# A change to a kernel

A Trainium2 kernel in Tile. Each change is traced through the code before it is run; then its result is given, and at the end why.

## The inputs

From the reference program:

~~~python
kernel_name = 'mk_adj_preln_d2_adj_256_8bd7a6'
def setup_inputs(seed: int = 0):
    np.random.seed(seed)
    _w = jnp.asarray
    def _rec_inputs():
        import jax
        import jax.numpy as jnp
        _gk = jax.random.key(seed)
        x = -0.0002928 + 1 * jax.random.normal(jax.random.fold_in(_gk, 1), (16, 1024, 256), jnp.float32)
        _a = jax.random.bernoulli(jax.random.fold_in(_gk, 2), 0.00390625, (1024, 1024))
        _a = jnp.logical_or(_a, jnp.swapaxes(_a, -1, -2))
        _a = jnp.logical_or(_a, jnp.eye(1024, dtype=bool))
        _af = _a.astype(jnp.float32)
        _af = _af * jax.random.uniform(jax.random.fold_in(_gk, 3), (1024, 1024), jnp.float32, 0.05, 5.06092)
        adj = _af
        return x, adj
    x, adj = _rec_inputs()
    def _L0_gnn_setup():
        import jax, jax.numpy as jnp
        import numpy as np
        HEADS = 4
        key = jax.random.key(seed)
        k1, k2, k3 = jax.random.split(key, 3)
        B, N, C = (16, 1024, 256)
        x = jax.random.normal(k1, (B, N, C), dtype=jnp.float32)
        para = jnp.ones((1, C, 32, 32), dtype=jnp.float32)
        adj = jax.random.normal(k2, (N, N), dtype=jnp.float32)
        kv_w = jax.random.normal(k3, (C, 2 * C), dtype=jnp.float32) * 0.02
        return {'x': x, 'para': para, 'adj': adj, 'kv_w': kv_w}
    _L0_gnn_all = _L0_gnn_setup()
    _L0_gnn_in = {k: v for k, v in _L0_gnn_all.items() if k in ('para', 'kv_w', )}
    del _L0_gnn_all
    def _L1_gnn_setup():
        import jax, jax.numpy as jnp
        import numpy as np
        EPS = 1e-05
        def _batchnorm(x, gamma, beta):
            mu = jnp.mean(x, axis=0)
            var = jnp.var(x, axis=0)
            return (x - mu) * jax.lax.rsqrt(var + EPS) * gamma + beta
        key = jax.random.key(seed)
        ks = jax.random.split(key, 4)
        b, n, d, h, o = (32, 2048, 256, 512, 256)
        features = jax.random.normal(ks[0], (b, n, d), dtype=jnp.float32)
        A = jax.random.uniform(ks[1], (n, n), dtype=jnp.float32)
        lim1 = float(np.sqrt(6.0 / (d + h)))
        W1 = jax.random.uniform(ks[2], (h, d), minval=-lim1, maxval=lim1, dtype=jnp.float32)
        b1 = jnp.zeros((h,), jnp.float32)
        lim2 = float(np.sqrt(6.0 / (h + o)))
        W2 = jax.random.uniform(ks[3], (o, h), minval=-lim2, maxval=lim2, dtype=jnp.float32)
        b2 = jnp.zeros((o,), jnp.float32)
        g1 = jnp.ones((h,), jnp.float32)
        be1 = jnp.zeros((h,), jnp.float32)
        g2 = jnp.ones((o,), jnp.float32)
        be2 = jnp.zeros((o,), jnp.float32)
        return {'features': features, 'A': A, 'W1': W1, 'b1': b1, 'g1': g1, 'be1': be1, 'W2': W2, 'b2': b2, 'g2': g2, 'be2': be2}
    _L1_gnn_all = _L1_gnn_setup()
    _L1_gnn_in = {k: v for k, v in _L1_gnn_all.items() if k in ('W1', 'b1', 'g1', 'be1', 'W2', 'b2', 'g2', 'be2', )}
    del _L1_gnn_all
    return {
        "x": x,
        "adj": adj,
        "L0_gnn_para": _L0_gnn_in["para"],
        "L0_gnn_kv_w": _L0_gnn_in["kv_w"],
        "L1_gnn_W1": _L1_gnn_in["W1"],
        "L1_gnn_b1": _L1_gnn_in["b1"],
        "L1_gnn_g1": _L1_gnn_in["g1"],
        "L1_gnn_be1": _L1_gnn_in["be1"],
        "L1_gnn_W2": _L1_gnn_in["W2"],
        "L1_gnn_b2": _L1_gnn_in["b2"],
        "L1_gnn_g2": _L1_gnn_in["g2"],
        "L1_gnn_be2": _L1_gnn_in["be2"],
    }
~~~

## The kernel

This version passes the check below.

~~~python
import math
from contextlib import ExitStack
import concourse.bass as bass
import concourse.tile as tile
from concourse import mybir
from concourse._compat import with_exitstack
from concourse.masks import make_identity
F32 = mybir.dt.float32
AF = mybir.ActivationFunctionType
ALU = mybir.AluOpType
AX = mybir.AxisListType
PSUM = bass.MemoryType.PSUM
DRAM = bass.MemoryType.DRAM
P = 128
HEADS = 4
EPS = 1e-5
@with_exitstack
def gnn_two_layers_kernel(
    ctx: ExitStack,
    tc: tile.TileContext,
    x: bass.AP,
    adj: bass.AP,
    adj_t: bass.AP,
    para: bass.AP,
    kv_w: bass.AP,
    w1_t: bass.AP,
    w2_t: bass.AP,
    vecs: bass.AP,
    out: bass.AP,
):
    nc = tc.nc
    B, N, C = x.shape
    H1 = w1_t.shape[1]
    NT = N // P
    CC = C // P
    HC = H1 // P
    HD = C // HEADS
    FB = 512
    NH = N // FB
    TH = 2
    NP = NT // TH
    HW = P // 2
    NG = NT // 2
    SCALE = (1.0 + 1e-06) / (math.sqrt(HD) + 1e-06)
    const = ctx.enter_context(tc.tile_pool(name="const", bufs=1))
    dram = ctx.enter_context(tc.tile_pool(name="dram", bufs=1, space=DRAM))
    ident = const.tile([P, P], F32, name="ident")
    make_identity(nc, ident)
    neg_half = const.tile([P, NT], F32, name="neg_half")
    nc.gpsimd.memset(neg_half, -0.5)
    vec = const.tile([P, 18], F32, name="vec")
    nc.sync.dma_start(out=vec, in_=vecs)
    b1, g1, be1 = (vec[:, i * HC : (i + 1) * HC] for i in range(3))
    b2, g2, be2 = (vec[:, 3 * HC + i * CC : 3 * HC + (i + 1) * CC] for i in range(3))
    stats1 = const.tile([P, HC, B * NH, 6], F32, name="stats1")
    stats2 = const.tile([P, CC, B * NH, 6], F32, name="stats2")
    x1_d = [dram.tile([P, NT, C], F32, name=f"x1_d{b}") for b in range(B)]
    aht_d = dram.tile([NH, NP, P, TH, FB], F32, name="aht_d")
    y1_d = [dram.tile([P, HC, FB], F32, name=f"y1_d{i}") for i in range(B * NH)]
    UNITS = B * CC * NH
    seen = const.tile([P, UNITS, FB // P, 2], F32, name="seen")
    ones = const.tile([P, 1], F32, name="ones")
    nc.gpsimd.memset(ones, 1.0)
    def rsqrt(dst, src, add, tmp):
        nc.gpsimd.tensor_scalar_add(tmp, src, add)
        nc.gpsimd.tensor_tensor(dst, tmp, neg_half[:, : dst.shape[1]], op=ALU.pow)
    def layers(shifted):
        kind = "s" if shifted else "f"
        st = ExitStack()
        big = st.enter_context(tc.tile_pool(name=f"big_{kind}", bufs=1))
        p1 = st.enter_context(tc.tile_pool(name=f"p1_{kind}", bufs=1))
        p2 = st.enter_context(tc.tile_pool(name=f"p2_{kind}", bufs=2))
        p3 = st.enter_context(tc.tile_pool(name=f"p3_{kind}", bufs=3))
        p4 = st.enter_context(tc.tile_pool(name=f"p4_{kind}", bufs=4))
        p5 = st.enter_context(tc.tile_pool(name=f"p5_{kind}", bufs=5))
        ps_sc = st.enter_context(tc.tile_pool(name=f"ps_sc_{kind}", bufs=2, space=PSUM))
        ps_o = st.enter_context(tc.tile_pool(name=f"ps_o_{kind}", bufs=1, space=PSUM))
        ps_t = st.enter_context(tc.tile_pool(name=f"ps_t_{kind}", bufs=1, space=PSUM))
        ps_mm = st.enter_context(tc.tile_pool(name=f"ps_mm_{kind}", bufs=2, space=PSUM))
        xs, hs, hts, ats, qs, ks, vs = {}, {}, {}, {}, {}, {}, {}
        csums, cbcs, weighted = {}, {}, {}
        complete = set()
        def bank(name):
            return ps_mm.tile([P, FB], F32, tag="mm", name=name)
        def product(dst, left, right, start, stop):
            for e in range(2):
                r = slice(e * HW, (e + 1) * HW)
                nc.tensor.matmul(dst[r], left[:, r], right, start=start, stop=stop)
        def load_x(b):
            xs[b] = p3.tile([P, NT, C], F32, tag="x", name=f"x_{b}")
            for half in range(2):
                t = slice(half * NT // 2, (half + 1) * NT // 2)
                nc.sync.dma_start(
                    out=xs[b][:, t], in_=x[b].rearrange("(t p) c -> p t c", p=P)[:, t]
                )
        def load_adj(q, th, name):
            t = p4.tile([P, TH, FB], F32, tag="adj", name=name)
            nc.sync.dma_start(
                out=t,
                in_=adj[th * TH * P : (th + 1) * TH * P, q * FB : (q + 1) * FB].rearrange(
                    "(t p) m -> p t m", p=P
                ),
            )
            return t
        load_x(0)
        kvw = big.tile([P, CC, 2 * C], F32, name="kvw")
        nc.sync.dma_start(out=kvw, in_=kv_w.rearrange("(k p) j -> p k j", p=P))
        para_sb = big.tile([P, CC, N], F32, name="para_sb")
        nc.sync.dma_start(out=para_sb, in_=para.rearrange("(k p) n -> p k n", p=P))
        w1 = big.tile([P, CC, H1], F32, name="w1")
        rows = big.tile([P, NH, NT], F32, name="rows")
        def broadcast_row(dst, col, name):
            for g in range(NT // 4):
                cb = p2.tile([P, 4, P], F32, tag="cb", name=f"cb_{name}_{g}")
                nc.vector.tensor_copy(
                    cb, col[:, 4 * g : 4 * g + 4].unsqueeze(2).to_broadcast([P, 4, P])
                )
                pt = bank(f"cbp_{name}_{g}")
                for j in range(4):
                    nc.tensor.transpose(pt[:, j * P : (j + 1) * P], cb[:, j, :], ident)
                nc.scalar.copy(dst[:, g * FB : (g + 1) * FB], pt)
                yield 0.5
        def load_adj_t(t, name):
            tile_ = p4.tile([P, N], F32, tag="adj", name=f"{name}_{t}")
            nc.sync.dma_start(out=tile_, in_=adj_t[t * P : (t + 1) * P, :])
            return tile_
        deg_sm = big.tile([P, 6, NT], F32, name="deg")
        row, diag, col, deg, tmp_deg, dinv = (deg_sm[:, i, :] for i in range(6))
        def degrees():
            nc.sync.dma_start(out=w1, in_=w1_t.rearrange("(k p) j -> p k j", p=P))
            nc.vector.tensor_reduce(row, rows.rearrange("p q t -> p t q"), AX.X, ALU.add)
            for t in range(NT):
                a = load_adj_t(t, "at1")
                db = p2.tile([P, P], F32, tag="cb", name=f"db_{t}")
                nc.vector.tensor_mul(db, a[:, t * P : (t + 1) * P], ident)
                nc.vector.tensor_reduce(diag[:, t : t + 1], db, AX.X, ALU.add)
                nc.vector.tensor_reduce(col[:, t : t + 1], a, AX.X, ALU.add)
                yield 0.0
            nc.vector.tensor_add(deg, col, row)
            nc.vector.tensor_sub(deg, deg, diag)
            rsqrt(dinv, deg, 1.0, tmp_deg)
            yield 0.0
        def graph():
            dbc = p1.tile([P, N], F32, tag="cbc", name="dbc")
            yield from broadcast_row(dbc, dinv, "deg")
            for t in range(NT):
                a = load_adj_t(t, "at2")
                blk = a[:, t * P : (t + 1) * P]
                nc.vector.tensor_add(blk, blk, ident)
                nc.vector.scalar_tensor_tensor(
                    a, a, dinv[:, t : t + 1], dbc, op0=ALU.mult, op1=ALU.mult
                )
                for g in range(NH):
                    nc.gpsimd.dma_start(
                        out=aht_d[g, t // TH, :, t % TH, :], in_=a[:, g * FB : (g + 1) * FB]
                    )
                yield 0.0
        def norm_relu(b, first):
            tag = "a" if first else "b"
            src = xs[b]
            st6 = p2.tile([P, NT, 6], F32, tag="st6", name=f"st6_{tag}_{b}")
            mv = p2.tile([P, NT, 2], F32, tag="mv", name=f"mv_{tag}_{b}")
            sm = p2.tile([P, 3, NT], F32, tag="lnsm", name=f"lnsm_{tag}_{b}")
            if first:
                csums[b] = p2.tile([P, NT], F32, tag="csum", name=f"csum_{b}")
            h = p2.tile([P, NT, C], F32, tag="h", name=f"h_{tag}_{b}")
            hs[tag, b] = h
            for half in range(2):
                ts = range(half * NT // 2, (half + 1) * NT // 2)
                sl = slice(ts[0], ts[-1] + 1)
                rstd, shift, tmp = (sm[:, i, sl] for i in range(3))
                for t in ts:
                    nc.vector.bn_stats(st6[:, t, :], src[:, t, :])
                    nc.vector.bn_aggr(mv[:, t, :], st6[:, t, :])
                rsqrt(rstd, mv[:, sl, 1], EPS, tmp)
                nc.vector.scalar_tensor_tensor(
                    shift, mv[:, sl, 0], -1.0, rstd, op0=ALU.mult, op1=ALU.mult
                )
                for t in ts:
                    nc.scalar.activation(
                        h[:, t, :],
                        src[:, t, :],
                        AF.Relu,
                        bias=sm[:, 1, t : t + 1],
                        scale=sm[:, 0, t : t + 1],
                        accum_out=csums[b][:, t : t + 1] if first else None,
                    )
                yield 0.0
        def transposed(b):
            h = hs["a", b]
            hts[b] = []
            for k in range(CC):
                ht = p3.tile([P, N], F32, tag="ht", name=f"ht_{b}_{k}")
                hts[b].append(ht)
                for g in range(NH):
                    pt = bank(f"htp_{b}_{k}_{g}")
                    for j in range(FB // P):
                        t = g * (FB // P) + j
                        nc.tensor.transpose(
                            pt[:, j * P : (j + 1) * P], h[:, t, k * P : (k + 1) * P], ident
                        )
                    copy = nc.scalar.copy if g else nc.vector.tensor_copy
                    copy(ht[:, g * FB : (g + 1) * FB], pt)
                    yield 0.5
        def weights(b, upto):
            csum, cbc = csums[b], cbcs[b]
            made = weighted.setdefault(b, [])
            while len(made) <= min(upto, NH * NP - 1):
                q, th = divmod(len(made), NP)
                a = load_adj(q, th, f"adj_{b}_{q}_{th}")
                w = p3.tile([P, TH, FB], F32, tag="w", name=f"w_{b}_{q}_{th}")
                if b == 0:
                    nc.vector.tensor_reduce(
                        rows[:, q, th * TH : (th + 1) * TH], a, AX.X, ALU.add
                    )
                for t in range(TH):
                    nc.scalar.activation(
                        w[:, t, :],
                        cbc[:, q * FB : (q + 1) * FB],
                        AF.Abs,
                        bias=csum[:, th * TH + t : th * TH + t + 1],
                        scale=-1.0,
                    )
                nc.scalar.activation(w, w, AF.Tanh, scale=-0.5 / C)
                nc.vector.scalar_tensor_tensor(w, w, 1.0, a, op0=ALU.add, op1=ALU.mult)
                made.append(w)
        def differences(b):
            cbcs[b] = p1.tile([P, N], F32, tag="cbc", name=f"cbc_{b}")
            yield from broadcast_row(cbcs[b], csums[b], f"c{b}")
            weights(b, 2)
        def queries(b):
            h = hs["a", b]
            qs[b] = [p4.tile([P, N], F32, tag="q", name=f"q_{b}_{k}") for k in range(CC)]
            for q in range(NH):
                cols = slice(q * FB, (q + 1) * FB)
                pgs = [bank(f"pg_{b}_{q}_{k}") for k in range(CC)]
                for th in range(NP):
                    i = q * NP + th
                    weights(b, i + 2)
                    for k in range(CC):
                        for j in range(TH):
                            t = th * TH + j
                            product(
                                pgs[k],
                                h[:, t, k * P : (k + 1) * P],
                                weighted[b][i][:, j, :],
                                t == 0,
                                t == NT - 1,
                            )
                        if th == NP - 1:
                            dst = qs[b][k][:, cols]
                            nc.vector.tensor_mul(dst, pgs[k], para_sb[:, k, cols])
                            nc.scalar.activation(dst, dst, AF.Relu, scale=SCALE)
                        yield 1.71
        def keys_values(b):
            ht = hts[b]
            ks[b] = [p4.tile([P, N], F32, tag="k", name=f"k_{b}_{k}") for k in range(CC)]
            for j in range(CC):
                for g in range(NH):
                    cols = slice(g * FB, (g + 1) * FB)
                    pk = bank(f"pk_{b}_{j}_{g}")
                    for k in range(CC):
                        product(
                            pk, kvw[:, k, j * P : (j + 1) * P], ht[k][:, cols], k == 0, k == CC - 1
                        )
                    nc.scalar.copy(ks[b][j][:, cols], pk)
                    yield 1.71
            vs[b] = [p4.tile([P, NT, P], F32, tag="v", name=f"v_{b}_{k}") for k in range(CC)]
            for g in range(NT // 2):
                pv = bank(f"pv_{b}_{g}").rearrange("p (j c) -> p j c", j=2)
                for j in range(2):
                    t = 2 * g + j
                    for k in range(CC):
                        product(
                            pv[:, j, :],
                            ht[k][:, t * P : (t + 1) * P],
                            kvw[:, k, C : 2 * C],
                            k == 0,
                            k == CC - 1,
                        )
                for k in range(CC):
                    nc.vector.tensor_copy(
                        vs[b][k][:, 2 * g : 2 * g + 2, :], pv[:, :, k * P : (k + 1) * P]
                    )
                yield 1.71
        def aggregate(b):
            h = hs["b", b]
            pieces = []
            def load(upto):
                while len(pieces) <= min(upto, NH * NP - 1):
                    g, th = divmod(len(pieces), NP)
                    a = p4.tile([P, TH, FB], F32, tag="adj", name=f"aht_{b}_{g}_{th}")
                    nc.sync.dma_start(out=a, in_=aht_d[g, th])
                    pieces.append(a)
            ats[b] = []
            for g in range(NH):
                at = p3.tile([P, CC, FB], F32, tag="ht", name=f"at_{b}_{g}")
                ats[b].append(at)
                pas = [bank(f"pa_{b}_{g}_{k}") for k in range(CC)]
                for th in range(NP):
                    i = g * NP + th
                    load(i + 2)
                    for k in range(CC):
                        for j in range(TH):
                            t = th * TH + j
                            product(
                                pas[k],
                                h[:, t, k * P : (k + 1) * P],
                                pieces[i][:, j, :],
                                t == 0,
                                t == NT - 1,
                            )
                        if th == NP - 1:
                            nc.vector.tensor_copy(at[:, k, :], pas[k])
                        yield 1.71
        def hidden(b):
            at = ats[b]
            parts = [(g, j) for g in range(NH) for j in range(HC)]
            if b == B - 1:
                parts.sort(key=lambda part: part[1])
            for g, j in parts:
                i = b * NH + g
                py = bank(f"py_{i}_{j}")
                for k in range(CC):
                    product(
                        py, w1[:, k, j * P : (j + 1) * P], at[g][:, k, :], k == 0, k == CC - 1
                    )
                y = p2.tile([P, FB], F32, tag="y", name=f"y_{i}_{j}")
                nc.scalar.activation(y, py, AF.Identity, bias=b1[:, j : j + 1])
                nc.vector.bn_stats(stats1[:, j, i, :], y)
                nc.gpsimd.dma_start(out=y1_d[i][:, j, :], in_=y)
                yield 1.71
        def normed(b):
            halves = norm_relu(b, False)
            for half in range(2):
                while (b, half) not in complete:
                    yield 0.1
                yield from halves if half else [next(halves)]
            nc.gpsimd.dma_start(out=x1_d[b], in_=xs[b])
        def load_and_norm(b):
            load_x(b)
            yield 0.0
            yield from norm_relu(b, True)
        def weave(main, *sides):
            side = (piece for part in sides for piece in part)
            for cost in main:
                yield cost + next(side, 0.0)
            yield from side
        def background(b):
            nothing = iter(())
            more = b + 1 < B
            if b == 0:
                yield from weave(queries(1), degrees())
                yield from weave(keys_values(1), graph())
                yield from load_and_norm(2)
            else:
                if more:
                    yield from weave(queries(b + 1), normed(b - 1))
                    yield from keys_values(b + 1)
                else:
                    yield from normed(b - 1)
                yield from weave(
                    aggregate(b - 1), load_and_norm(b + 2) if b + 2 < B else nothing
                )
            products = hidden(b - 1) if b > 0 else nothing
            for _ in range(HC):
                if b > 0:
                    yield next(products)
            if b + 2 < B:
                yield from differences(b + 2)
                yield from transposed(b + 2)
            yield from products
        def run(*parts):
            for part in parts:
                for _ in part:
                    pass
        def shifted_attention(b):
            for hd in range(HEADS):
                k, e = divmod(hd, 2)
                r = slice(e * HD, (e + 1) * HD)
                for t in range(NT):
                    name = f"{b}_{hd}_{t}"
                    sc = ps_sc.tile([P, N], F32, tag="sc", name=f"sc_{name}")
                    for g in range(NH):
                        nc.tensor.matmul(
                            sc[:, g * FB : (g + 1) * FB],
                            qs[b][k][r, t * P : (t + 1) * P],
                            ks[b][k][r, g * FB : (g + 1) * FB],
                            start=True,
                            stop=True,
                        )
                    sm = p2.tile([P, 3], F32, tag="smx", name=f"smx_{name}")
                    nc.vector.tensor_reduce(sm[:, 0:1], sc, AX.X, ALU.max, negate=True)
                    pr = p5.tile([P, N], F32, tag="p", name=f"p_{name}")
                    nc.scalar.activation(
                        pr, sc, AF.Exp, bias=sm[:, 0:1], accum_out=sm[:, 1:2]
                    )
                    nc.vector.reciprocal(sm[:, 2:3], sm[:, 1:2])
                    pt = p5.tile([P, N], F32, tag="p", name=f"pt_{name}")
                    for g in range(NH):
                        tp = bank(f"tp_{name}_{g}")
                        for j in range(FB // P):
                            m = g * (FB // P) + j
                            nc.tensor.transpose(
                                tp[:, j * P : (j + 1) * P], pr[:, m * P : (m + 1) * P], ident
                            )
                        nc.scalar.copy(pt[:, g * FB : (g + 1) * FB], tp)
                    po = bank(f"po_{name}")
                    for m in range(NT):
                        nc.tensor.matmul(
                            po[:, :HD],
                            pt[:, m * P : (m + 1) * P],
                            vs[b][k][:, m, r],
                            start=(m == 0),
                            stop=(m == NT - 1),
                        )
                    dst = xs[b][:, t, hd * HD : (hd + 1) * HD]
                    nc.vector.scalar_tensor_tensor(
                        dst, po[:, :HD], sm[:, 2:3], dst, op0=ALU.mult, op1=ALU.add
                    )
        def scores(b, k, f, g):
            made = []
            for m in (2 * g, 2 * g + 1):
                sc = ps_sc.tile([P, 2, FB], F32, tag="sc", name=f"sc_{b}_{k}_{f}_{m}")
                for e in range(2):
                    r = slice(e * HD, (e + 1) * HD)
                    nc.tensor.matmul(
                        sc[:, e, :],
                        ks[b][k][r, m * P : (m + 1) * P],
                        qs[b][k][r, f * FB : (f + 1) * FB],
                        start=True,
                        stop=True,
                    )
                pr = p5.tile([P, 2, FB], F32, tag="p", name=f"p_{b}_{k}_{f}_{m}")
                nc.scalar.activation(pr, sc, AF.Exp)
                made.append(pr)
            return made
        class Unit:
            def __init__(self, b, k, f):
                self.at = (b, k, f)
                self.name = f"{b}_{k}_{f}"
                self.acc = None
            def add(self, pr):
                if self.acc is None:
                    self.acc = p2.tile([P, 2, FB], F32, tag="acc", name=f"acc_{self.name}")
                    self.held = pr
                elif self.held is not None:
                    nc.vector.tensor_add(self.acc, self.held, pr)
                    self.held = None
                else:
                    nc.vector.tensor_add(self.acc, self.acc, pr)
            def values(self, g, prs):
                b, k, f = self.at
                if g == 0:
                    self.o = ps_o.tile([P, FB], F32, tag="o", name=f"o_{self.name}")
                for i, pr in enumerate(prs):
                    m = 2 * g + i
                    for e in range(2):
                        r = slice(e * HD, (e + 1) * HD)
                        nc.tensor.matmul(
                            self.o[r, :],
                            vs[b][k][:, m, r],
                            pr[:, e, :],
                            start=(m == 0),
                            stop=(m == NT - 1),
                        )
                if g == NG - 1:
                    self.os = p2.tile([P, FB], F32, tag="os", name=f"os_{self.name}")
                    nc.scalar.copy(self.os, self.o)
            def finish(self):
                b, k, f = self.at
                J = FB // P
                sums = ps_o.tile([P, J, 2], F32, tag="o", name=f"sums_{self.name}")
                for j in range(J):
                    for e in range(2):
                        nc.tensor.matmul(
                            sums[:, j, e : e + 1],
                            self.acc[:, e, j * P : (j + 1) * P],
                            ones,
                            start=True,
                            stop=True,
                        )
                inv = seen[:, (b * CC + k) * NH + f]
                nc.vector.reciprocal(inv, sums)
                pt = ps_t.tile([P, FB], F32, tag="ot", name=f"ot_{self.name}")
                for j in range(J):
                    nc.tensor.transpose(
                        pt[:, j * P : (j + 1) * P], self.os[:, j * P : (j + 1) * P], ident
                    )
                nc.vector.tensor_mul(
                    self.os.rearrange("p (j e c) -> p j e c", e=2, c=HD),
                    pt.rearrange("p (j e c) -> p j e c", e=2, c=HD),
                    inv.unsqueeze(3).to_broadcast([P, J, 2, HD]),
                )
                dst = xs[b][:, f * J : (f + 1) * J, k * P : (k + 1) * P]
                nc.vector.tensor_add(dst, self.os.rearrange("p (j c) -> p j c", c=P), dst)
                if k == CC - 1:
                    complete.add((b, f))
        def attention():
            units = [Unit(b, k, f) for b in range(B) for k in range(CC) for f in range(NH)]
            steps = [(u, g) for u in units for g in range(NG)]
            per_graph = CC * NH * NG
            before = ended = None
            bg, done, total = iter(()), 0.0, 0.0
            for s in range(len(steps) + 2):
                adds = []
                if s < len(steps):
                    unit, g = steps[s]
                    b = unit.at[0]
                    if s % per_graph == 0:
                        run(bg)
                        bg, done = background(b), 0.0
                        total = 41.0 * (b + 1 < B) + 41.0 * (b > 0) + 3.0 * (b + 2 < B)
                        total -= 12.0 * (b == B - 1)
                    made = scores(*unit.at, g)
                    adds = list(made)
                    due = total * (s % per_graph + 1) / per_graph
                else:
                    due += 3.0
                if ended is not None:
                    ended.finish()
                    if (B - 1, ended.at[2]) in complete:
                        yield
                ended = None
                if before is not None:
                    (last, g_last), prs = before
                    last.values(g_last, prs)
                    if g_last == NG - 1:
                        ended = last
                while done < due:
                    cost = next(bg, None)
                    if adds:
                        unit.add(adds.pop(0))
                    if cost is None:
                        break
                    done += cost
                for pr in adds:
                    unit.add(pr)
                before = (steps[s], made) if s < len(steps) else None
            run(bg)
        with st:
            if shifted:
                for b in range(B):
                    if b == 0:
                        run(norm_relu(0, True))
                    else:
                        run(load_and_norm(b))
                    run(differences(b), transposed(b), queries(b))
                    if b == 0:
                        run(degrees(), graph())
                    run(keys_values(b))
                    shifted_attention(b)
                    complete.update((b, half) for half in range(2))
                    run(normed(b), aggregate(b), hidden(b))
            else:
                with tc.manual_schedule(engines={mybir.EngineType.PE}):
                    run(norm_relu(0, True), differences(0), transposed(0), keys_values(0))
                    run(weave(queries(0), load_and_norm(1)), differences(1), transposed(1))
                    end = normed(B - 1)
                    for _ in attention():
                        next(end)
                    run(end, aggregate(B - 1), hidden(B - 1))
    def second(kind, midway=None):
        st = ExitStack()
        wp = st.enter_context(tc.tile_pool(name=f"wp_{kind}", bufs=1))
        yp = st.enter_context(tc.tile_pool(name=f"yp_{kind}", bufs=1))
        xp = st.enter_context(tc.tile_pool(name=f"xp_{kind}", bufs=5))
        io = st.enter_context(tc.tile_pool(name=f"io_{kind}", bufs=3))
        ps = st.enter_context(tc.tile_pool(name=f"ps_{kind}", bufs=4, space=PSUM))
        def affine(stats, gamma, beta, n, name):
            mv = wp.tile([P, n, 2], F32, name=f"mv_{name}")
            sm = wp.tile([P, 4, n], F32, name=f"sm_{name}")
            for j in range(n):
                nc.vector.bn_aggr(mv[:, j, :], stats[:, j].rearrange("p a s -> p (a s)"))
            s, sh, rstd, tmp = (sm[:, i, :] for i in range(4))
            rsqrt(rstd, mv[:, :, 1], EPS, tmp)
            nc.vector.tensor_mul(s, rstd, gamma)
            nc.vector.tensor_mul(sh, mv[:, :, 0], s)
            nc.vector.tensor_sub(sh, beta, sh)
            return s, sh
        xos = []
        def load_x1():
            b = len(xos)
            pool, tag = (xp, "xo") if b % 8 < 5 else (io, "yin")
            xo = pool.tile([P, NT, C], F32, tag=tag, name=f"xo_{kind}_{b}")
            nc.sync.dma_start(out=xo, in_=x1_d[b])
            xos.append(xo)
        with st:
            w2 = wp.tile([P, HC, C], F32, name="w2")
            nc.sync.dma_start(out=w2, in_=w2_t.rearrange("(k p) c -> p k c", p=P))
            s1, sh1 = affine(stats1, g1, be1, HC, "1")
            y2 = [yp.tile([P, CC, N], F32, name=f"y2_{kind}_{b}") for b in range(B)]
            for i in range(B * NH):
                b, g = divmod(i, NH)
                y = io.tile([P, HC, FB], F32, tag="yin", name=f"yin_{kind}_{i}")
                nc.sync.dma_start(out=y, in_=y1_d[i])
                for j in range(HC):
                    nc.scalar.activation(
                        y[:, j, :],
                        y[:, j, :],
                        AF.Relu,
                        bias=sh1[:, j : j + 1],
                        scale=s1[:, j : j + 1],
                    )
                for k in range(CC):
                    pz = ps.tile([P, FB], F32, tag="pz", name=f"pz_{kind}_{i}_{k}")
                    for j in range(HC):
                        nc.tensor.matmul(
                            pz,
                            w2[:, j, k * P : (k + 1) * P],
                            y[:, j, :],
                            start=(j == 0),
                            stop=(j == HC - 1),
                        )
                    dst = y2[b][:, k, g * FB : (g + 1) * FB]
                    nc.vector.tensor_scalar_add(dst, pz, b2[:, k : k + 1])
                    nc.vector.bn_stats(stats2[:, k, i, :], dst)
                if i % 4 == 3 and len(xos) < 5:
                    load_x1()
                if i == B * NH // 2 and midway is not None:
                    midway(ps.tile([P, FB], F32, tag="pz", name=f"good_{kind}")[:, 0:1])
            s2, sh2 = affine(stats2, g2, be2, CC, "2")
            for b in range(B):
                while len(xos) < min(b + 8, B):
                    load_x1()
                xo = xos[b]
                for k in range(CC):
                    nc.scalar.activation(
                        y2[b][:, k, :],
                        y2[b][:, k, :],
                        AF.Identity,
                        bias=sh2[:, k : k + 1],
                        scale=s2[:, k : k + 1],
                    )
                for g in range(NT // 2):
                    pt = ps.tile([P, 2, C], F32, tag="pz", name=f"pt_{kind}_{b}_{g}")
                    for j in range(2):
                        t = 2 * g + j
                        for k in range(CC):
                            nc.tensor.transpose(
                                pt[:, j, k * P : (k + 1) * P],
                                y2[b][:, k, t * P : (t + 1) * P],
                                ident,
                            )
                    dst = xo[:, 2 * g : 2 * g + 2, :]
                    nc.vector.tensor_add(dst, pt, dst)
                nc.gpsimd.dma_start(out=out[b].rearrange("(t p) c -> p t c", p=P), in_=xo)
    fp = ctx.enter_context(tc.tile_pool(name="fp", bufs=1))
    bad = fp.tile([1, 1], mybir.dt.int32, name="bad")
    def flag(good):
        ext = fp.tile([P, 4], F32, name="ext")
        flat = seen.rearrange("p u j e -> p (u j e)")
        nc.vector.tensor_reduce(ext[:, 0:1], flat, AX.X, ALU.max)
        nc.vector.tensor_reduce(ext[:, 1:2], flat, AX.X, ALU.min)
        nc.vector.tensor_scalar(ext[:, 0:1], ext[:, 0:1], 1e25, None, op0=ALU.is_le)
        nc.vector.tensor_scalar(ext[:, 1:2], ext[:, 1:2], 1e-30, None, op0=ALU.is_ge)
        nc.vector.tensor_mul(ext[:, 2:3], ext[:, 0:1], ext[:, 1:2])
        nc.tensor.matmul(good[0:1, :], ext[:, 2:3], ones, start=True, stop=True)
        nc.vector.tensor_scalar(bad, good[0:1, :], -1.0, float(P), op0=ALU.mult, op1=ALU.add)
    layers(False)
    second("f", flag)
    again = nc.values_load(bad[0:1, 0:1], min_val=0, max_val=P)
    with tc.If(again > 0):
        layers(True)
        second("s")
def kernel(**inputs):
    import numpy as _np
    import concourse.bacc as _bacc
    from concourse.bass_utils import run_bass_kernel_spmd as _run
    a = {k: _np.asarray(v) for k, v in inputs.items()}
    B, N, C = a["x"].shape
    def columns(v):
        return v.reshape(-1, P).T
    arrays = {
        "x": a["x"],
        "adj": a["adj"],
        "adj_t": a["adj"].T,
        "para": a["L0_gnn_para"].reshape(C, N),
        "kv_w": a["L0_gnn_kv_w"],
        "w1_t": a["L1_gnn_W1"].T,
        "w2_t": a["L1_gnn_W2"].T,
        "vecs": _np.concatenate(
            [columns(a["L1_gnn_" + n]) for n in ("b1", "g1", "be1", "b2", "g2", "be2")], axis=1
        ),
    }
    arrays = {f"in_{k}_dram": _np.ascontiguousarray(v) for k, v in arrays.items()}
    nc = _bacc.Bacc("TRN2", target_bir_lowering=False, num_devices=1)
    args = [
        nc.dram_tensor(k, v.shape, mybir.dt.from_np(v.dtype), kind="ExternalInput").ap()
        for k, v in arrays.items()
    ]
    args.append(nc.dram_tensor("out_0_dram", (B, N, C), F32, kind="ExternalOutput").ap())
    with tile.TileContext(nc) as tc:
        gnn_two_layers_kernel(tc, *args)
    r = _run(nc, [arrays], core_ids=[0])
    return r.results[0]["out_0_dram"]
~~~

## The check

Each version is built for the chip and then run in the instruction-level simulator with its race detector on. The run must end, and the outputs must be finite and agree with the reference within bounds. A version can fail by a data race, a semaphore race, a deadlock, NaN or inf, wrong values, a read of memory that it has not written, or a refusal by the build. The simulator fills memory that was never written with NaN and refuses most reads of bytes that still belong to an earlier tile. Tile gives a tile its slot at its first write; tiles of one tag take their slots in the order in which the code first writes them, while other ready work may be reordered; a deadlock over slots is found when the kernel is built.

## Change 1, to the kernel above

~~~diff
--- before.py
+++ after.py
@@ -1,5 +1,6 @@
 import math
 from contextlib import ExitStack
+from itertools import chain
 import concourse.bass as bass
 import concourse.tile as tile
 from concourse import mybir
@@ -58,8 +59,8 @@
     aht_d = dram.tile([NH, NP, P, TH, FB], F32, name="aht_d")
     y1_d = [dram.tile([P, HC, FB], F32, name=f"y1_d{i}") for i in range(B * NH)]
     UNITS = B * CC * NH
-    seen = const.tile([P, UNITS, FB // P, 2], F32, name="seen")
-    ones = const.tile([P, 1], F32, name="ones")
+    seen = const.tile([P, 2, UNITS], F32, name="seen")
+    ones = const.tile([P, HD], F32, name="ones")
     nc.gpsimd.memset(ones, 1.0)
     def rsqrt(dst, src, add, tmp):
         nc.gpsimd.tensor_scalar_add(tmp, src, add)
@@ -186,6 +187,7 @@
                         accum_out=csums[b][:, t : t + 1] if first else None,
                     )
                 yield 0.0
+        TOP = -1.0
         def transposed(b):
             h = hs["a", b]
             hts[b] = []
@@ -199,8 +201,7 @@
                         nc.tensor.transpose(
                             pt[:, j * P : (j + 1) * P], h[:, t, k * P : (k + 1) * P], ident
                         )
-                    copy = nc.scalar.copy if g else nc.vector.tensor_copy
-                    copy(ht[:, g * FB : (g + 1) * FB], pt)
+                    nc.vector.tensor_copy(ht[:, g * FB : (g + 1) * FB], pt)
                     yield 0.5
         def weights(b, upto):
             csum, cbc = csums[b], cbcs[b]
@@ -208,7 +209,7 @@
             while len(made) <= min(upto, NH * NP - 1):
                 q, th = divmod(len(made), NP)
                 a = load_adj(q, th, f"adj_{b}_{q}_{th}")
-                w = p3.tile([P, TH, FB], F32, tag="w", name=f"w_{b}_{q}_{th}")
+                w = p4.tile([P, TH, FB], F32, tag="w", name=f"w_{b}_{q}_{th}")
                 if b == 0:
                     nc.vector.tensor_reduce(
                         rows[:, q, th * TH : (th + 1) * TH], a, AX.X, ALU.add
@@ -227,7 +228,6 @@
         def differences(b):
             cbcs[b] = p1.tile([P, N], F32, tag="cbc", name=f"cbc_{b}")
             yield from broadcast_row(cbcs[b], csums[b], f"c{b}")
-            weights(b, 2)
         def queries(b):
             h = hs["a", b]
             qs[b] = [p4.tile([P, N], F32, tag="q", name=f"q_{b}_{k}") for k in range(CC)]
@@ -236,7 +236,7 @@
                 pgs = [bank(f"pg_{b}_{q}_{k}") for k in range(CC)]
                 for th in range(NP):
                     i = q * NP + th
-                    weights(b, i + 2)
+                    weights(b, i + 3)
                     for k in range(CC):
                         for j in range(TH):
                             t = th * TH + j
@@ -317,7 +317,7 @@
             at = ats[b]
             parts = [(g, j) for g in range(NH) for j in range(HC)]
             if b == B - 1:
-                parts.sort(key=lambda part: part[1])
+                parts.sort(key=lambda part: part[1] + 1.5 * part[0])
             for g, j in parts:
                 i = b * NH + g
                 py = bank(f"py_{i}_{j}")
@@ -325,7 +325,7 @@
                     product(
                         py, w1[:, k, j * P : (j + 1) * P], at[g][:, k, :], k == 0, k == CC - 1
                     )
-                y = p2.tile([P, FB], F32, tag="y", name=f"y_{i}_{j}")
+                y = p4.tile([P, FB], F32, tag="y", name=f"y_{i}_{j}")
                 nc.scalar.activation(y, py, AF.Identity, bias=b1[:, j : j + 1])
                 nc.vector.bn_stats(stats1[:, j, i, :], y)
                 nc.gpsimd.dma_start(out=y1_d[i][:, j, :], in_=y)
@@ -363,12 +363,17 @@
                     aggregate(b - 1), load_and_norm(b + 2) if b + 2 < B else nothing
                 )
             products = hidden(b - 1) if b > 0 else nothing
-            for _ in range(HC):
-                if b > 0:
+            if b > 0:
+                for _ in range(HC):
                     yield next(products)
             if b + 2 < B:
-                yield from differences(b + 2)
-                yield from transposed(b + 2)
+                made = chain(differences(b + 2), transposed(b + 2))
+                for i in range(3):
+                    yield TOP
+                    yield next(made) + next(made)
+                    if i == 0:
+                        weights(b + 2, 2)
+                    yield from (cost for _, cost in zip(range(2 if i == 0 else 1), products))
             yield from products
         def run(*parts):
             for part in parts:
@@ -467,33 +472,32 @@
                 if g == NG - 1:
                     self.os = p2.tile([P, FB], F32, tag="os", name=f"os_{self.name}")
                     nc.scalar.copy(self.os, self.o)
+            def divide(self):
+                b, k, f = self.at
+                self.pt = ps_t.tile([P, FB], F32, tag="t", name=f"sums_{self.name}")
+                for e in range(2):
+                    r = slice(e * HD, (e + 1) * HD)
+                    nc.tensor.matmul(
+                        self.pt[r, :], ones, self.acc[:, e, :], start=True, stop=True
+                    )
+                inv = p1.tile([P, FB], F32, tag="inv", name=f"inv_{self.name}")
+                for j in range(FB // P):
+                    c = slice(j * P, (j + 1) * P)
+                    nc.vector.reciprocal(inv[:, c], self.pt[:, c])
+                nc.vector.tensor_mul(self.os, self.os, inv)
+                u = (b * CC + k) * NH + f
+                nc.vector.tensor_reduce(seen[:, 0, u : u + 1], inv, AX.X, ALU.max)
+                nc.vector.tensor_reduce(seen[:, 1, u : u + 1], inv, AX.X, ALU.min)
             def finish(self):
                 b, k, f = self.at
                 J = FB // P
-                sums = ps_o.tile([P, J, 2], F32, tag="o", name=f"sums_{self.name}")
-                for j in range(J):
-                    for e in range(2):
-                        nc.tensor.matmul(
-                            sums[:, j, e : e + 1],
-                            self.acc[:, e, j * P : (j + 1) * P],
-                            ones,
-                            start=True,
-                            stop=True,
-                        )
-                inv = seen[:, (b * CC + k) * NH + f]
-                nc.vector.reciprocal(inv, sums)
-                pt = ps_t.tile([P, FB], F32, tag="ot", name=f"ot_{self.name}")
+                pt = ps_t.tile([P, FB], F32, tag="t", name=f"ot_{self.name}")
                 for j in range(J):
                     nc.tensor.transpose(
                         pt[:, j * P : (j + 1) * P], self.os[:, j * P : (j + 1) * P], ident
                     )
-                nc.vector.tensor_mul(
-                    self.os.rearrange("p (j e c) -> p j e c", e=2, c=HD),
-                    pt.rearrange("p (j e c) -> p j e c", e=2, c=HD),
-                    inv.unsqueeze(3).to_broadcast([P, J, 2, HD]),
-                )
                 dst = xs[b][:, f * J : (f + 1) * J, k * P : (k + 1) * P]
-                nc.vector.tensor_add(dst, self.os.rearrange("p (j c) -> p j c", c=P), dst)
+                nc.vector.tensor_add(dst, pt.rearrange("p (j c) -> p j c", c=P), dst)
                 if k == CC - 1:
                     complete.add((b, f))
         def attention():
@@ -501,7 +505,7 @@
             steps = [(u, g) for u in units for g in range(NG)]
             per_graph = CC * NH * NG
             before = ended = None
-            bg, done, total = iter(()), 0.0, 0.0
+            bg, done, total, top = iter(()), 0.0, 0.0, False
             for s in range(len(steps) + 2):
                 adds = []
                 if s < len(steps):
@@ -509,6 +513,7 @@
                     b = unit.at[0]
                     if s % per_graph == 0:
                         run(bg)
+                        top = False
                         bg, done = background(b), 0.0
                         total = 41.0 * (b + 1 < B) + 41.0 * (b > 0) + 3.0 * (b + 2 < B)
                         total -= 12.0 * (b == B - 1)
@@ -522,18 +527,25 @@
                     if (B - 1, ended.at[2]) in complete:
                         yield
                 ended = None
+                if top:
+                    done += next(bg)
+                    top = False
                 if before is not None:
                     (last, g_last), prs = before
                     last.values(g_last, prs)
                     if g_last == NG - 1:
+                        last.divide()
                         ended = last
-                while done < due:
+                while done < due and not top:
                     cost = next(bg, None)
                     if adds:
                         unit.add(adds.pop(0))
                     if cost is None:
                         break
-                    done += cost
+                    if cost == TOP:
+                        top = True
+                    else:
+                        done += cost
                 for pr in adds:
                     unit.add(pr)
                 before = (steps[s], made) if s < len(steps) else None
@@ -545,7 +557,8 @@
                         run(norm_relu(0, True))
                     else:
                         run(load_and_norm(b))
-                    run(differences(b), transposed(b), queries(b))
+                    run(differences(b), transposed(b))
+                    run(queries(b))
                     if b == 0:
                         run(degrees(), graph())
                     run(keys_values(b))
@@ -554,8 +567,11 @@
                     run(normed(b), aggregate(b), hidden(b))
             else:
                 with tc.manual_schedule(engines={mybir.EngineType.PE}):
-                    run(norm_relu(0, True), differences(0), transposed(0), keys_values(0))
+                    run(norm_relu(0, True), differences(0), transposed(0))
+                    weights(0, 2)
+                    run(keys_values(0))
                     run(weave(queries(0), load_and_norm(1)), differences(1), transposed(1))
+                    weights(1, 2)
                     end = normed(B - 1)
                     for _ in attention():
                         next(end)
@@ -649,13 +665,12 @@
     bad = fp.tile([1, 1], mybir.dt.int32, name="bad")
     def flag(good):
         ext = fp.tile([P, 4], F32, name="ext")
-        flat = seen.rearrange("p u j e -> p (u j e)")
-        nc.vector.tensor_reduce(ext[:, 0:1], flat, AX.X, ALU.max)
-        nc.vector.tensor_reduce(ext[:, 1:2], flat, AX.X, ALU.min)
+        nc.vector.tensor_reduce(ext[:, 0:1], seen[:, 0, :], AX.X, ALU.max)
+        nc.vector.tensor_reduce(ext[:, 1:2], seen[:, 1, :], AX.X, ALU.min)
         nc.vector.tensor_scalar(ext[:, 0:1], ext[:, 0:1], 1e25, None, op0=ALU.is_le)
         nc.vector.tensor_scalar(ext[:, 1:2], ext[:, 1:2], 1e-30, None, op0=ALU.is_ge)
         nc.vector.tensor_mul(ext[:, 2:3], ext[:, 0:1], ext[:, 1:2])
-        nc.tensor.matmul(good[0:1, :], ext[:, 2:3], ones, start=True, stop=True)
+        nc.tensor.matmul(good[0:1, :], ext[:, 2:3], ones[:, 0:1], start=True, stop=True)
         nc.vector.tensor_scalar(bad, good[0:1, :], -1.0, float(P), op0=ALU.mult, op1=ALU.add)
     layers(False)
     second("f", flag)
~~~

### Trace

**Step 1. The hunks in order.**
- Import of `chain`.
- `seen` goes from [P,64,4,2] to [P,2,64]; `ones` goes from [P,1] to [P,64].
- `TOP = -1.0` is added; `transposed` copies with VectorE only.
- Tag `w` moves from p3 to p4; `differences` loses `weights(b, 2)`; `queries` looks ahead `i + 3`.
- The last graph's `hidden` order changes; tag `y` moves from p2 to p4.
- `background` splits differences and transposes into three pairs, each preceded by `TOP`.
- New `divide`: tag `t` in ps_t, tag `inv` in p1, two matmuls, reciprocals, multiply, two reduces. `finish` is shortened.
- `attention` gains the flag `top` and calls `divide`.
- Both start sequences are rearranged; `flag` reads the new `seen` and `ones[:, 0:1]`.

**Step 2. SBUF bytes per partition in `layers(False)`.**
- const: 512 + 32 + 96 + 3072 + 1536 + 512 + 256 = 6016.
- big: 4096 + 8192 + 4096 + 64 + 192 = 16640.
- p1: 4096 + 2048 = 6144.
- p2: 2 × (2048 cb + 192 + 64 + 96 + 32 + 8192 h + 4096 acc + 2048 os) = 33536.
- p3: 3 × (8192 x + 4096 ht) = 36864.
- p4: 4 × (5 × 4096 + 2048 y) = 90112.
- p5: 5 × 4096 = 20480.

The total is 209792. The Trainium skill's SBUF page gives 224 − 16, about 208 KiB usable, so 3200 bytes remain. `second` holds 131072 + 40960 + 24576 + 4096 plus small tiles and const. Its const shrinks by 1312, so it needs less than before. The shifted copy has no acc, os or inv. Space holds.

**Step 3. PSUM.** ps_sc takes 2 × 4 KiB = 4 banks, ps_o 1, ps_t 1 and ps_mm 2, which makes 8. `sums_` and `ot_` both carry tag `t`, so there is still one slot. `self.pt[r, :]` is 64 × 512 fp32, exactly one bank.

**Step 4. Is the `divide` arithmetic right?** `acc[:, e, :]` has keys on partitions and 512 queries on the free axis. With `ones` [128,64] stationary, the output row block `r` holds the key sum of head e, repeated on 64 rows. `self.o[r, :]` is vs[m, r].T @ pr, with head dims on rows and queries on columns. Hence `os * inv` divides each query column by its own sum. The transpose gives [query, (e c)], which is the layout of `dst` over k*P:(k+1)*P. The two matmuls write quadrants 0-1 and 2-3. The PSUM page's zero region covers only the quadrants written, so the second start leaves the first half alone. Each is a single start/stop product.

**Step 5. Is `acc` complete at `divide`?** Take unit 0, whose steps are s = 0..3. At s=3 the leftover loop `for pr in adds: unit.add(pr)` ends before `before = (steps[s], made)`. At s=4, `values(3)` runs and then `divide`, so all 8 tiles have been added. The next unit's acc takes the second slot. At s=256 the last unit does values and divide, and at s=257 it does finish; the loop bound `len(steps) + 2` includes both.

**Step 6. Can the ordered PE stream deadlock over tag `t` or `inv`?** PE order is sums(u), background, scores, ot(u), ..., sums(u+1). ot(u) needs the four reciprocals, which need sums(u). It also needs the multiply, which needs the ScalarE copy of o. sums(u+1) needs `tensor_add(dst, pt...)`, which follows ot(u). `inv` of u+1 waits on the multiply and reduces of u, none of which needs later PE work. There is no backward edge. ps_o now holds only `o`, and each waits for the previous copy to `os`.

**Step 7. Operand legality.** The reciprocals read PSUM and write fp32 SBUF. `tensor_mul` has two SBUF inputs, both from partition 0. `finish` has one PSUM input and one SBUF input. No GpSimd operand is in PSUM.

**Step 8. Are all bytes of `seen` written?** u = (b*2+k)*2+f runs over 0..63 in both rows, before `flag`. An infinite sum gives inv 0, below 1e-30. A zero sum gives inf, above 1e25. `ones[:, 0:1]` keeps M=1 and N=1 for `good[0:1, :]`.

**Step 9. The `TOP` protocol.** `chain(differences, transposed)` yields 2 + 4 = 6, and three trips take two each. Trip 0 writes both halves of cbc, then `weights(b + 2, 2)` reads it. Trip 1 makes ht k=0 and trip 2 makes ht k=1. `TOP` sets `top`; the next step calls `next(bg)`, which always finds the pair's cost. At a graph boundary `run(bg)` drains the generator, ignores costs and is followed by `top = False`. Does `zip(range(n), products)` lose an item? The range is pulled first, so it stops without touching products. The counts are 4 + 2 + 1 + 1 = 8 hidden parts. For b=0, `products` is empty and zip simply ends.

**Step 10. Tag `ht`, 3 slots.** After aggregate(b-1), at_0 and at_1 are live; ht_0 takes the third. ht_1 needs at_0, whose four readers (g=0, j=0..3) are issued by `for _ in range(HC)` before the transposes. The slot frees from earlier PE work.

**Step 11. Tag `w`, 4 slots, and `adj`.** At i=0, three tiles exist and one more is made. At i=3, tile 6 takes the slot of tile 2, consumed at i=2. At i=7 the `min(..., 7)` cap stops it. `weights(b + 2, 2)` follows the end of queries(b+1), so only three tiles are live. Each adj tile of `weights` is freed by its own `scalar_tensor_tensor`, while aggregate keeps at most two pieces ahead and has finished by then.

**Step 12. Who writes cbc before each weights call?** Graph 0: differences(0) precedes `weights(0, 2)`. Graph 1: differences(1), after queries(0) has read all of cbc_0. dbc sits between queries(1) and cbc_2. `rows` is filled by `weights(0, 2)` and queries(0), which runs to its end before degrees. In the shifted path, `run(queries(b))` begins with `weights(b, 3)` after differences, and degrees follows.

**Step 13. ps_mm, 2 banks.** queries and aggregate hold both banks, but their weave partners normed, degrees and load_and_norm take none. divide and finish use ps_t. Each pair of `made` closes its own banks.

**Step 14. Last graph.** The sort keys give g0j0, g0j1, g1j0, g0j2, g1j1, g0j3, g1j2, g1j3. All eight appear once, after both at tiles exist. `complete` and the two yields to `end` are unchanged, since `finish` still adds (b, f).

**Step 15. Weighing.** No fault was found. The riskiest new access is the sharing of the single ps_t slot by sums and transposes under fixed PE order. It is closed by the reciprocals depending on no later PE work. Next comes ht_1's slot, closed by the four `next(products)`. The SBUF margin of 3200 bytes is thin but positive. The forecast is that this version will pass.

Verdict before the run: it passes the check (chance of passing: 88 in 100).

### Result

The version passed the check.

## Why change 1 passed

A near version deadlocked:

~~~text
DeadlockException: Deadlock detected!
Tile x_4_2503 (needed by I-2504, InstDMACopy from kernel.py::94) is waiting for a slot of tag 'x' of pool 'p3_f' (bufs=3); all of that tag's slots are held by x_1_359, x_2_1180, x_3_1683.
Tile py_0_2_2048 (needed by I-2049, InstMatmult from kernel.py::89) is waiting for a slot of tag 'mm' of pool 'ps_mm_f' (bufs=2); all of that tag's slots are held by htp_3_1_0_2015, htp_3_1_1_2021.
Tile ht_3_1_2014 (needed by I-2026, InstTensorCopy from kernel.py::209) is waiting for a slot of tag 'ht' of pool 'p3_f' (bufs=3); all of that tag's slots are held by at_0_0_1670, at_0_1_1824, ht_3_0_1995.
[cut]
~~~

From that version to this one:

~~~diff
--- before.py
+++ after.py
@@ -189,8 +189,4 @@
                 yield 0.0
         TOP = -1.0
-        def at_tops(main):
-            for _ in range(2, 8, 2):
-                yield TOP
-                yield sum(cost for _, cost in zip(range(2), main))
         def transposed(b):
             h = hs["a", b]
@@ -206,6 +202,5 @@
                             pt[:, j * P : (j + 1) * P], h[:, t, k * P : (k + 1) * P], ident
                         )
-                    copy = nc.scalar.copy if g else nc.vector.tensor_copy
-                    copy(ht[:, g * FB : (g + 1) * FB], pt)
+                    nc.vector.tensor_copy(ht[:, g * FB : (g + 1) * FB], pt)
                     yield 0.5
         def weights(b, upto):
@@ -369,10 +364,15 @@
                 )
             products = hidden(b - 1) if b > 0 else nothing
-            for _ in range(2):
-                if b > 0:
+            if b > 0:
+                for _ in range(HC):
                     yield next(products)
             if b + 2 < B:
-                yield from at_tops(chain(differences(b + 2), transposed(b + 2)))
-                weights(b + 2, 2)
+                made = chain(differences(b + 2), transposed(b + 2))
+                for i in range(3):
+                    yield TOP
+                    yield next(made) + next(made)
+                    if i == 0:
+                        weights(b + 2, 2)
+                    yield from (cost for _, cost in zip(range(2 if i == 0 else 1), products))
             yield from products
         def run(*parts):
~~~

The easiest break is the three-slot tag `ht`, shared by `at` and `ht`. After `aggregate(b - 1)`, at_0 and at_1 hold two slots and ht_0 takes the third, so ht_1 needs at_0's slot. `hidden` reads at_0 in its first four parts (g=0, j=0..3). This version issues all four with `for _ in range(HC): yield next(products)` before any transpose.

The near version issued only two (`for _ in range(2)`). It then ran all three pairs of `at_tops(chain(differences(b + 2), transposed(b + 2)))` before any more of `products`. Its message closes the cycle. ht_3_1 waits while at_0_0, at_0_1 and ht_3_0 hold `ht`. Banks htp_3_1_0 and htp_3_1_1 cannot be copied out without ht_3_1. py_0_2 waits for one of those two `mm` banks. at_0_0 is freed only after py_0_2 and the part after it, both behind the transposes in the order fixed by `tc.manual_schedule(engines={mybir.EngineType.PE})`. The x_4 wait is likely a consequence.

The deciding rule, that a slot frees only after its tile's last access (here at_0_0's last reader), fits the code's sharing and the message.

The trace in hindsight. The forecast was right. Step 10 decided it: it counts three `ht` slots and names the four readers of at_0 issued by `for _ in range(HC)`. Step 15 ranked that risk second, behind ps_t, though the near run broke on it.

Step 2 is slightly false: "so 3200 bytes remain". Its sum of 209792 omits pool `fp`, entered before `layers(False)`. `bad` and `ext` add 64 bytes at the 32-byte padding that step used for the small tiles, giving 209856 and leaving about 3,000. The conclusion stands.

The pass settles, for the simulator, the doubts over ps_t sharing, the `TOP` handling and the thin SBUF margin. The chip was not run.

To carry over. When background work is reordered under a fixed PE order, count for each shared tag which old tile's slot a new tile takes. Check that every reader of that old tile is issued before the PE work whose evacuation needs the new tile.
